# A change to a kernel

A Trainium2 kernel in raw Bass. Each change is traced through the code before it is run; then its result is given, and at the end why.

## The inputs

From the reference program:

~~~python
kernel_name = 'mk_xattn_ffn_d4_seqx_r8_65de11'
~~~

The reference program's inputs, by name, type and shape:

~~~text
x: float32 [2, 256, 512]
ctx_4096: float32 [2, 512, 512]
mask_1x1xSxS2_ff0: float32 [1, 1, 256, 512]
L0_xattn_x1_scale: float32 [1]
L0_xattn_x1_zp: float32 [1]
L0_xattn_x2_scale: float32 [1]
L0_xattn_x2_zp: float32 [1]
L0_ffn_qweight: int32 [8, 512, 16]
L0_ffn_lut4: float32 [512, 16]
L0_ffn_lut8: float32 [512, 256]
L0_ffn_bias: float32 [512]
L1_xattn_Wq_d: float32 [512, 64]
L1_xattn_W_qk: float32 [64, 512]
L1_xattn_Wkv_d: float32 [512, 32]
L1_xattn_Wv_u: float32 [32, 512]
L1_ffn_w_gate: float32 [1376, 512]
L1_ffn_w_up: float32 [1376, 512]
L1_ffn_w_down: float32 [512, 1376]
L1_ffn_s_gate: float32 [1]
L1_ffn_s_up: float32 [1]
L1_ffn_s_down: float32 [1]
L2_xattn_q_proj_w: float32 [4096, 512]
L2_xattn_k_proj_w: float32 [1024, 512]
L2_xattn_v_proj_w: float32 [1024, 512]
L2_xattn_o_proj_w: float32 [512, 4096]
L2_xattn_q_norm_w: float32 [128]
L2_xattn_k_norm_w: float32 [128]
L2_ffn_router_weight: float32 [64, 512]
L2_ffn_router_bias: float32 [64]
L2_ffn_expert_bias: float32 [64, 512]
L3_xattn_conv_w: float32 [1, 2, 7]
L3_xattn_bn_gamma: float32 [1]
L3_xattn_bn_beta: float32 [1]
L3_ffn_Wb: float32 [512, 512]
L3_ffn_bias: float32 [512]
L3_ffn_Wr: float32 [8, 512]
L3_ffn_A: float32 [8, 16, 512]
L3_ffn_Bm: float32 [8, 512, 16]
~~~

## The kernel

This version passes the check below. Parts that the changes do not touch are left out, as marked.

~~~python
from contextlib import ExitStack
import numpy as np
import concourse.bass as bass
from concourse import mybir
F32, BF16, I32, U16, F32R = mybir.dt.float32, mybir.dt.bfloat16, mybir.dt.int32, mybir.dt.uint16, mybir.dt.float32r
ALU = mybir.AluOpType
ACT = mybir.ActivationFunctionType
AX = mybir.AxisListType
P = 128
B, SEQ, D = 2, 256, 512
CTX = 512
TILES = B * SEQ // P
TPB = SEQ // P
KT = D // P
CTILES = B * CTX // P
# ... lines 16 to 19 left out
class Own:
    def __init__(self, engine, semaphore):
        self.engine, self.semaphore, self.count = engine, semaphore, 0
    def __call__(self, instruction):
        instruction.then_inc(self.semaphore, 1)
        self.count += 1
    def wait(self):
        self.engine.wait_ge(self.semaphore, self.count)
class Core:
    def __init__(self, nc, stack):
        self.nc, self.stack, self.norms, self.turned, self.label = nc, stack, 0, 0, ""
        self.used, self.stale = [], []
        sb = self.sbuf
        self.x = sb("x", [P, TILES, D], F32)
        self.xn = sb("xn", [P, TILES, D], F32)
        self.xnT = sb("xnT", [P, KT, TILES * P], F32)
        self.ctxT = sb("ctxT", [P, KT, B * CTX], F32)
        self.ident = sb("ident", [P, P], F32)
        self.ident16 = sb("ident16", [P, P], BF16)
        self.ones = sb("ones", [P, P], F32)
        self.minus_half = sb("minus_half", [P, 8], F32)
        self.stats = sb("stats", [P, TILES, 6], F32)
        self.meanvar = sb("meanvar", [P, TILES, 2], F32)
        self.varep = sb("varep", [P, TILES], F32)
        self.rstd = sb("rstd", [P, TILES], F32)
        bisection_buffers(self)
        self.bank = [stack.enter_context(nc.psum_tensor(f"bank{i}", [P, 512], F32)) for i in range(BANKS)]
        self.vown = Own(nc.vector, self.keep("vector_own"))
        self.pown = Own(nc.gpsimd, self.keep("gpsimd_own"))
        self.aown = Own(nc.scalar, self.keep("scalar_own"))
        self.variance_ready = self.keep("variance_ready")
        self.rstd_ready = self.keep("rstd_ready")
        self.xn_ready = self.keep("xn_ready")
        self.xnT_in_psum = self.keep("xnT_in_psum")
        self.down_psum = self.keep("down_psum")
        self.last_updated = self.keep("last_updated")
        self.down_scale = self.sbuf("down_scale", [P, TILES], F32)
        self.xnT_ready = self.keep("xnT_ready")
        self.x_loaded = self.keep("x_loaded")
        self.tile_variance = self.keep("tile_variance")
        self.tile_rstd = self.keep("tile_rstd")
        self.tile_xn = self.keep("tile_xn")
        self.tile_norms = 0
        self.ctxT_loaded = self.keep("ctxT_loaded")
    def sbuf(self, name, shape, dtype, stack=None, side="left"):
        return (stack or self.stack).enter_context(self.nc.sbuf_tensor(self.label + name, shape, dtype, side=side))
# ... lines 66 to 68 left out
    def begin(self, layer):
        self.label = layer.__name__ + "_"
# ... lines 71 to 74 left out
    def keep(self, name):
        return self.stack.enter_context(self.nc.semaphore(name))
def at(step, per, c):
    i, offset = step
    return per * offset + c if i is None else i * (2 * per) + (per * offset + c)
def after(step, steps=1):
    return step[0], step[1] + steps
def is_start(step):
    return step[0] is None and step[1] == 0
class LoopOwn:
    def __init__(self, engine, semaphore, i, per, base):
        self.engine, self.semaphore, self.i, self.per, self.base, self.count = engine, semaphore, i, per, base, 0
    def __call__(self, instruction):
        instruction.then_inc(self.semaphore, 1)
        self.count += 1
# ... lines 90 to 95 stand in the diff
    def __call__(self, instruction):
        instruction.then_inc(self.semaphore, 1)
        self.count += 1
    def wait(self):
        self.engine.wait_ge(self.semaphore, at(self.step, self.per, self.count))
# ... lines 101 to 103 left out
def norm_statistics(k):
    v = k.nc.vector
    for t in range(TILES):
        k.vown(v.bn_stats(k.stats[:, t, :], k.x[:, t, :]))
    k.vown.wait()
    for t in range(TILES):
        k.vown(v.bn_aggr(k.meanvar[:, t, :], k.stats[:, t, :]))
    k.vown.wait()
    v.tensor_scalar(k.varep[:, :], k.meanvar[:, :, 1], EPS, None, ALU.add).then_inc(k.variance_ready, 1)
def norm_rows(k, n, halves=None):
    v = k.nc.vector
    v.wait_ge(k.rstd_ready, n + 1)
    for t in range(TILES):
        to, source = k.xn[:, t, :], k.x[:, t, :]
        if halves is not None:
# ... lines 119 to 140 left out
def tile_norms_vector(k, n, ready=None):
    v, own = k.nc.vector, k.vown
    done = {}
    def stats(t):
        if ready is not None:
# ... lines 146 to 148 left out
    def aggregate(t):
        v.wait_ge(own.semaphore, done["s", t])
        own(v.bn_aggr(k.meanvar[:, t, :], k.stats[:, t, :]))
        done["a", t] = own.count
    def variance(t):
        v.wait_ge(own.semaphore, done["a", t])
        v.tensor_scalar(k.varep[:, t:t + 1], k.meanvar[:, t, 1:2], EPS, None, ALU.add).then_inc(k.tile_variance, 1)
    def rows(t):
# ... lines 157 to 176 left out
    v, own = k.nc.vector, k.vown
# ... lines 178 to 199 left out
class TernaryWeights:
    PIECES = [(GATE, f, P, INNER) for f in range(KT)] + [(UP, f, P, INNER) for f in range(KT)] + \
# ... lines 202 to 204 left out
    def __init__(self, k, stack, dram, scratch):
        sb = lambda name, shape, dtype: k.sbuf("tw_" + name, shape, dtype, stack)
        small = lambda name, shape, dtype: k.sbuf("tw_" + name, shape, dtype)
        self.dram, self.scratch = dram, scratch
        self.total = small("total", [P, len(self.PIECES)], F32)
        self.sums = small("sums", [P, 3], F32)
        self.bound = small("bound", [P, 2, 3], F32)
        self.winv = small("winv", [P, 3], F32)
        self.wscale = small("wscale", [P, 3], F32)
        self.scales = small("scales", [P, 3], F32)
        self.raw = sb("raw", [P, 2, PIECE], F32)
        self.rounded = sb("rounded", [P, 2, PIECE], BF16)
        names = ("scales_loaded", "zeroed", "summed", "total_psum", "totals_taken", "bounds_ready", "rounded_ready")
        self.scales_loaded, self.zeroed, self.summed, self.total_psum, self.totals_taken, self.bounds_ready, \
            self.rounded_ready = (k.keep("tw_" + x) for x in names)
        self.loaded = [k.keep(f"tw_loaded{p}") for p in range(2)]
        self.stored = [k.keep(f"tw_stored{p}") for p in range(2)]
# ... lines 222 to 225 left out
def ternary_load(k, i, loads_before):
    tw, sp = k.ternary, k.nc.sync
    w, f, rows, width = tw.PIECES[i]
# ... lines 229 to 245 left out
def ternary_sums_scalar(k, i):
    tw, a = k.ternary, k.nc.scalar
    _, _, rows, width = tw.PIECES[i]
# ... lines 249 to 252 left out
    a.activation(raw, raw, ACT.Abs, accum_out=tw.total[0:rows, i:i + 1]).then_inc(tw.summed, 1)
def ternary_sums_vector(k, i):
    tw, v = k.ternary, k.nc.vector
    _, _, rows, width = tw.PIECES[i]
# ... lines 257 to 264 left out
def ternary_bounds_vector(k, bank):
# ... lines 266 to 269 left out
        last = k.vown(v.tensor_reduce(tw.sums[:, w:w + 1], bank[:, tw.FIRST_OF[w]:tw.FIRST_OF[w + 1]], AX.X, ALU.add))
    k.vown.wait()
    v.engine_nop().then_inc(tw.totals_taken, 1)
    k.vown(v.tensor_scalar(tw.sums[:, :], tw.sums[:, :], 1.0 / (INNER * D), None, ALU.mult))
    k.vown.wait()
    k.vown(v.tensor_scalar(tw.bound[:, 0, :], tw.sums[:, :], EPS, None, ALU.add))
    k.vown(v.tensor_tensor(tw.wscale[:, :], tw.sums[:, :], tw.scales[:, :], ALU.mult))
    k.vown.wait()
    k.vown(v.reciprocal(tw.winv[:, :], tw.bound[:, 0, :]))
    k.vown(v.tensor_scalar(tw.bound[:, 1, :], tw.bound[:, 0, :], -1.0, None, ALU.mult))
    k.vown.wait()
# ... lines 281 to 284 left out
    for i, (w, f, rows, width) in enumerate(tw.PIECES):
# ... lines 286 to 296 left out
def ternary_round_sync(k):
    tw, sp = k.ternary, k.nc.sync
    count = len(tw.PIECES)
    def store(i):
        w, f, rows, width = tw.PIECES[i]
# ... lines 302 to 306 left out
        sp.dma_start(ternary_of(tw.scratch[w], w, f, rows, width, 3 * P), source).then_inc(tw.stored[n % 2], 16)
    sp.wait_ge(tw.summed, count)
# ... lines 309 to 317 left out
def layer0(k, dram):
# ... lines 319 to 323 left out
    PLANES, BITS = 4, 32
# ... lines 325 to 328 left out
    CODES = 2 ** PLANES
    OT = D // P
    with ExitStack() as s:
# ... lines 332 to 360 left out
        S_ = {x: k.sem(f"l0_{x}") for x in names}
# ... lines 362 to 364 left out
        with nc.Block(no_gpsimd_drain=True) as block:
            @block.sync
            def _(sp):
# ... lines 368 to 375 left out
                sp.dma_start(k.ctxT[:, :, :], dram["ctxT"].rearrange("(f p) r -> p f r", p=P)).then_inc(k.ctxT_loaded, 16)
# ... lines 377 to 379 left out
            def _(g):
# ... lines 381 to 414 left out
            def _(v):
# ... lines 416 to 419 left out
                def choose(o):
                    v.wait_ge(S_["leaves_ready"], o + 1)
                    if o in BY_POOL:
                        v.wait_ge(S_["leaves_pool"], list(BY_POOL).index(o) + 1)
                    left = tree[:, o % BUFFERS, :, :]
                    for level in range(1, PLANES):
                        step = 2 ** (level - 1)
                        count = CODES // 2 // (2 * step)
# ... lines 428 to 495 left out
            def _(a):
# ... lines 497 to 569 left out
            def _(pe):
# ... lines 571 to 668 left out
class ContextParts:
    def __init__(self, k, stack):
        self.parts = k.sbuf("context_parts", [P, 2, KT, B * CTX], F32R, stack, side="right")
        self.high, self.low = k.keep("context_high"), k.keep("context_low")
def context_split(k):
    c, g = k.context, k.nc.gpsimd
    for f in range(KT):
        g.tensor_copy(c.parts[:, 0, f, :], k.ctxT[:, f, :]).then_inc(c.high, 1)
        g.wait_ge(c.high, f + 1)
        g.tensor_tensor(c.parts[:, 1, f, :], k.ctxT[:, f, :], c.parts[:, 0, f, :], ALU.subtract).then_inc(c.low, 1)
class LatentWeights:
    def __init__(self, k, stack):
        sb = lambda name, shape, dtype: k.sbuf("l1_" + name, shape, dtype, stack)
        self.wq = sb("wq", [P, KT, 2 * LQ], F32)
        self.wkv = sb("wkv", [P, KT, P], F32)
        self.raw_v = sb("raw_v", [P, D], F32)
        self.raw_qk = sb("raw_qk", [P, HEADS1 * P], F32)
        self.wqk = sb("wqk", [P, 2, HEADS1 * P], F32R)
        self.wv = sb("wv", [P, D], F32R)
        self.keysT = sb("keysT", [P, B, CTX], F32R)
        self.qk_loaded, self.ctx_loaded, self.wq_loaded, self.wqk_high, self.wqk_low, self.wv_high, self.keys_psum, \
            self.keys_high = (k.keep("l1w_" + x) for x in ("qk_loaded", "ctx_loaded", "wq_loaded", "wqk_high", "wqk_low",
                                                           "wv_high", "keys_psum", "keys_high"))
# ... lines 692 to 703 left out
def layer1_attention(k, dram):
# ... lines 705 to 708 left out
    HEADS, HD = HEADS1, D // HEADS1
    SCALE = LKV ** -0.5
    QUADS = HEADS // 4
    UNITS = TILES * HEADS
# ... lines 713 to 718 left out
    with ExitStack() as s:
# ... lines 720 to 730 left out
        k.flags = k.xn[:, 3, :].bitcast(BF16).rearrange("p (j c) -> p j c", j=2)
# ... lines 732 to 735 left out
        S_ = {x: k.sem(f"l1a_{x}") for x in names}
        S, T, O, Q, X = k.bank[0:3], k.bank[3:5], k.bank[5], k.bank[6], k.bank[7]
        first = k.bank[0:2]
# ... lines 739 to 747 left out
        with nc.Block(no_gpsimd_drain=True) as block:
            @block.sync
            def _(sp):
# ... lines 751 to 753 left out
            def _(g):
# ... lines 755 to 760 left out
            def _(pe):
# ... lines 762 to 830 left out
                for b in range(B):
                    pe.wait_ge(k.xnT_ready, TILES * m + TPB * (b + 1))
                    rows = slice(b * SEQ, (b + 1) * SEQ)
# ... lines 834 to 865 left out
            def _(v):
# ... lines 867 to 920 left out
                counts = 0
# ... lines 922 to 965 left out
            def _(a):
# ... lines 967 to 971 left out
                def exponentials(u):
# ... lines 973 to 975 left out
                    a.activation(probs[:, u % 4, :], S[u % 3][:, :], ACT.Exp, bias=negmax[:, tile(u), head(u):head(u) + 1],
                                 accum_out=sums[:, tile(u), head(u):head(u) + 1]).then_inc(S_["probs_ready"], 1)
# ... lines 978 to 1012 left out
def layer1_ffn(k, dram):
# ... lines 1014 to 1020 left out
    with ExitStack() as s:
# ... lines 1022 to 1046 left out
        half = lambda h: slice(h * TPB, (h + 1) * TPB)
        G, U, T, O = k.bank[0:2], k.bank[2:4], k.bank[4:6], k.bank[6:8]
        with nc.Block(no_gpsimd_drain=True) as block:
            @block.sync
            def _(sp):
# ... lines 1052 to 1061 left out
            def _(g):
# ... lines 1063 to 1068 left out
            def _(a):
# ... lines 1070 to 1073 left out
                for t in range(TILES):
                    a.wait_ge(k.tile_xn, TILES * n + t + 1)
                    a.activation(t1[:, t, :], k.xn[:, t, :], ACT.Abs, accum_out=beta[:, t:t + 1]).then_inc(beta_ready, 1)
                x4T_copy(0)
                x4T_copy(1)
                def x8T_copy(t):
                    for half, (first, last) in enumerate(((0, 8), (8, IT))):
                        a.wait_ge(x8T_psum, 2 * t + half + 1)
                        rows = P if half == 0 else TAIL
# ... lines 1083 to 1108 left out
            def _(v):
# ... lines 1110 to 1190 left out
            def _(pe):
# ... lines 1192 to 1201 left out
                def turn8(t):
                    pe.wait_ge(x8_ready, t + 1)
                    for f in range(IT):
                        rows = P if f < IT - 1 else TAIL
                        half = f // 8
                        if f % 8 == 0 and t >= 1:
                            pe.wait_ge(x8T_ready, 2 * (t - 1) + half + 1)
# ... lines 1209 to 1226 left out
                def down(t):
# ... lines 1228 to 1231 left out
                    for f in range(IT):
                        rows = P if f < IT - 1 else TAIL
# ... lines 1234 to 1261 left out
class GroupWeights:
    def __init__(self, k, stack, dram):
        sb = lambda name, shape, dtype: k.sbuf("l2_" + name, shape, dtype, stack)
        self.sp = k.nc.sync
        self.ctxT2 = k.context.parts
        self.wq = sb("wq2", [P, 2, KT, GW2], F32R)
        self.wkv = sb("wkv2", [P, 2, KT, 2 * HD2], F32R)
        self.raw_kv = sb("raw_kv", [P, KT, 2 * HD2], F32)
        self.raw_q = sb("raw_qo", [P, KT, GW2], F32)
        self.wq_dram = dram["wqT"].rearrange("(f p) (g c) -> g p f c", p=P, c=GW2)
        self.wkv_dram = dram["wkvT"].rearrange("(f p) (g c) -> g p f c", p=P, c=2 * HD2)
        self.kv_loaded, self.q_loaded, self.kv_high, self.q_high, self.kv_low, self.q_low = (k.keep("l2w_" + x) for x in (
            "kv_loaded", "q_loaded", "kv_high", "q_high", "kv_low", "q_low"))
# ... lines 1275 to 1284 left out
        last = g.tensor_tensor(gw.wkv[:, 1, f:f + 2], gw.raw_kv[:, f:f + 2, :], gw.wkv[:, 0, f:f + 2], ALU.subtract)
# ... lines 1286 to 1290 left out
        last = g.tensor_tensor(gw.wq[:, 1, f], gw.raw_q[:, f, :], gw.wq[:, 0, f], ALU.subtract)
# ... lines 1292 to 1300 left out
def layer2_attention(k, dram):
    nc, n, gw = k.nc, k.tile_norms - 1, k.group_weights
    HEADS, GROUPS, HD, REP, GW = 32, GROUPS2, HD2, REP2, GW2
    STEPS = GROUPS * B
    UNITS = REP * TPB
    PAIRS = REP
    CHUNKS = 1 + TPB
    KV = CPB // 2
    COPIES = KV + TPB
# ... lines 1310 to 1320 stand in the diff
        wo = k.sbuf("wo2", [P, 2, REP, D], F32R, s)
        raw_o = gw.raw_q
        rows = k.xn
        k.flags = k.xn[:, 3, :].bitcast(BF16).rearrange("p (j c) -> p j c", j=2)
        masked = k.xnT[:, 0:2, :]
# ... lines 1326 to 1332 left out
        values = k.sbuf("values2", [P, 2, CTILES, HD], F32R, s)
# ... lines 1334 to 1337 left out
        probsT = k.sbuf("probsT2", [P, 2, 2, CPB, SEQ], F32R, s)
        statistics = k.stats[:, :, :].rearrange("p t s -> p (t s)")
        negmax, sums, inverse = (statistics[:, j * UNITS:(j + 1) * UNITS] for j in range(3))
        names = ("mask_loaded", "o_loaded", "o_high", "o_low", "xnT_psum", "xnT_high", "xnT_low",
                 "keyscale_ready", "stepped", "kv_psum", "q_psum", "rows_copied",
# ... lines 1343 to 1349 stand in the diff
        batch = lambda step: step[1] % B
        def group(step):
            i, offset = step
            return offset // 2 if i is None else i + offset // 2
        def kv_bank(step, j):
            return (S if is_start(step) else J)[j]
        def chunk_rows(step, c):
            return probs[:, 2, :] if is_start(step) and c == KEYS else rows[:, c, :]
        def added(step, c):
            return at(after(step), TPB, c)
        def headed(step, c):
            return at(after(step), 2, c)
        def turned(step, c):
            b, source = batch(step), R[:, :]
            if c == KEYS:
# ... lines 1365 to 1370 stand in the diff
                def load_o(group):
                    sp.dma_start(raw_o[:, :, :], wo_dram[group]).then_inc(S_["o_loaded"], 16)
                def spread_inverse(step):
                    sp.wait_ge(S_["inverse_ready"], at(step, 1, 1))
                    sp.dma_start(k.inverse_dram[:, :], inverse).then_inc(S_["inverse_stored"], 16)
                    sp.wait_ge(S_["inverse_stored"], at(step, 16, 16))
                    sp.dma_start(spread, k.inverse_dram.rearrange("q u -> (q u)").unsqueeze(0)
                                 .broadcast_to([P, P * UNITS])).then_inc(S_["spread_loaded"], 16)
                def run(step, last=False):
                    if step[1] % 2 == 1:
                        if not last:
                            sp.wait_ge(gw.kv_low, group(step) + 2)
                            gw.load_kv(group(step) + 2)
                        sp.wait_ge(gw.q_low, group(step) + 2)
                        load_o(group(step))
                        if not last:
                            sp.wait_ge(S_["o_low"], 2 * group(step) + 2)
                            gw.load_q(group(step) + 2)
                    spread_inverse(step)
# ... lines 1390 to 1397 left out
                run((None, 0))
                with sp.Fori(0, STEPS // 2 - 1) as i:
                    run((i, 1))
                    run((i, 2))
                run((None, STEPS - 1), last=True)
# ... lines 1403 to 1406 left out
            def _(g):
# ... lines 1408 to 1414 left out
                def o_weights_low(step, half):
                    heads = slice(half * REP // 2, (half + 1) * REP // 2)
                    if half == 0:
# ... lines 1418 to 1420 left out
                def norm(step, own, c):
                    g.wait_ge(S_["rows_copied"], at(step, COPIES, KV if c == KEYS else KV + c + 1))
                    g.sem_inc(S_["stepped"], 1)
# ... lines 1424 to 1430 left out
                def scale_heads(step, j):
                    heads = slice(2 * j, 2 * j + 2)
# ... lines 1433 to 1436 left out
                    factors = spread.rearrange("p (q u) -> p u q", u=UNITS)[:, 2 * TPB * j:2 * TPB * (j + 1), :]
                    g.tensor_tensor(now, now, factors, ALU.mult).then_inc(S_["mix_scaled"], 1)
                    g.wait_ge(S_["out_added"], added(after(step, -1), TPB))
                    g.wait_ge(S_["mix_scaled"], at(step, 2, j + 1))
                    g.sem_inc(S_["stepped"], 1)
                    g.tensor_copy(headsT[:, 0, heads, :], mixed[:, heads, :]).then_inc(S_["heads_high"], 1)
# ... lines 1443 to 1459 stand in the diff
                        return
# ... lines 1461 to 1467 stand in the diff
                g.sem_inc(S_["heads_low"], 2)
                own = StepOwn(g, S_["gpsimd_steps"], start, 2 * CHUNKS)
                tile_norm_gpsimd(k, n, 2)
# ... lines 1471 to 1481 stand in the diff
            @block.tensor
            def _(pe):
                def product(out, stationary, moving, half=None):
                    count = len(stationary)
                    tiles = range(count) if half is None else range(count)[half * count // 2:(half + 1) * count // 2]
                    for f in tiles:
                        for x, (a, b) in enumerate(PARTS):
                            last = pe.matmul(out, stationary[f][a], moving[f][b], start=f == 0 and x == 0,
                                             stop=f == count - 1 and x == 2)
                    return last
                def project_kv(step, j, h):
                    if j == 0 and h == 0:
                        pe.wait_ge(gw.kv_low, group(step) + 1)
                    if h == 0 and step[0] is None and step[1] == 1:
                        pe.wait_ge(S_["rows_copied"], KV + j + 1)
                    elif h == 0:
                        pe.wait_ge(S_["rows_copied"], at(after(step, -1), COPIES, KV + j + 1))
                        pe.wait_ge(S_["out_added"], added(after(step, -3), j + 1))
# ... lines 1500 to 1505 left out
                def project_q(step, t, half):
                    if half == 0 and t == 0:
                        pe.wait_ge(gw.q_low, group(step) + 1)
                    if half == 0 and not is_start(step):
                        pe.wait_ge(S_["values_low"], at(step, KV, t + 1))
                    token = (batch(step) * TPB + t) * P
                    if half == 0 and is_start(step):
                        pe.wait_ge(k.last_updated, t + 1)
                        pe.wait_ge(S_["xnT_low"], t + 1)
                    last = product(J[t][:, :],
                                   [[xnT2[:, a, f, token:token + P] for a in range(2)] for f in range(KT)],
                                   [[wq[:, b, f, :] for b in range(2)] for f in range(KT)], half)
                    if half == 1:
                        last.then_inc(S_["q_psum"], 1)
                def project_out(step, t, half, drained=None):
                    if t == 0:
                        pe.wait_ge(S_["o_low"], 2 * group(step) + half + 1)
                        pe.wait_ge(S_["heads_low"], headed(step, half + 1))
                    if half == 0 and drained is not None:
                        pe.wait_ge(S_["rows_copied"], at(drained, COPIES, KV + t + 1))
                    elif half == 0:
                        pe.wait_ge(S_["out_added"], added(after(step, -1), t + 1))
                    token = t * P
                    last = product(J[t][:, :],
                                   [[headsT[:, a, h, token:token + P] for a in range(2)] for h in range(REP)],
                                   [[wo[:, x, h, :] for x in range(2)] for h in range(REP)], half)
                    if half == 1:
                        last.then_inc(S_["out_psum"], 1)
# ... lines 1534 to 1541 left out
                def scores(step, u):
                    h, q = u // TPB, u % TPB
                    if not is_start(step) or u >= 2:
                        pe.wait_ge(S_["max_ready"], at(step, UNITS, u - 1))
# ... lines 1546 to 1553 left out
                def turn_probs(step, u):
                    if not is_start(step) or u >= 2:
                        pe.wait_ge(S_["probsT_low"], at(step, UNITS, u - 1))
                    pe.wait_ge(S_["exp_ready"], at(step, UNITS, u + 1))
# ... lines 1558 to 1561 left out
                def mix(step, p):
                    if not is_start(step) or p >= 1:
                        pe.wait_ge(S_["mix_copied"], at(step, PAIRS, p))
                    pe.wait_ge(S_["probsT_low"], at(step, UNITS, 2 * p + 2))
# ... lines 1566 to 1569 left out
                def fill(step, u, first, last):
                    following, before = after(step), after(step, -1)
# ... lines 1572 to 1586 left out
                    if not first:
                        drained = None if last else following
                        if u == 5:
                            project_out(before, 0, 0, drained)
                        if u == 6:
                            project_out(before, 0, 1, drained)
                        if u == 7:
                            project_out(before, 1, 0, drained)
                            project_out(before, 1, 1, drained)
                def run(step, first=False, last=False):
                    following, before = after(step), after(step, -1)
                    for u in range(UNITS):
                        fill(step, u, first, last)
                        turn_probs(step, u)
                        if u + 2 < UNITS:
                            scores(step, u + 2)
                        elif not last:
                            scores(following, u + 2 - UNITS)
                        if u == 0 and not first:
                            mix(before, PAIRS - 1)
                        if u == 2:
                            mix(step, 0)
                        if u == 5:
                            mix(step, 1)
                        if u == 6:
                            mix(step, 2)
                        if not last and u in (4, 5, 6):
                            turn_rows(following, TURNS[u - 4])
                start, final = (None, 0), (None, STEPS - 1)
# ... lines 1616 to 1622 left out
                pe.sem_inc(S_["kv_psum"], 1)
# ... lines 1624 to 1649 left out
            def _(a):
                def sum_squares(c, h, source):
                    return a.activation(squares[:, h, :], source, ACT.Square,
                                        accum_out=ssq[:, c, h:h + 1])
# ... lines 1654 to 1675 left out
                def rowsT_high(step, c):
                    a.wait_ge(S_["rowsT_psum"], at(step, CHUNKS, TURNS.index(c) + 1))
# ... lines 1678 to 1682 left out
                def exponentials(step, u):
                    a.wait_ge(S_["max_ready"], at(step, UNITS, u + 1))
                    if u >= 3:
                        a.wait_ge(S_["probsT_psum"], at(step, UNITS, u - 2))
                    elif not is_start(step):
                        a.wait_ge(S_["probsT_psum"], at(step, UNITS, min(u - 1, 0)))
                    a.activation(probs[:, u % 3, :], masked[:, u % 2, :], ACT.Exp, bias=negmax[:, u:u + 1],
                                 scale=-1.0, accum_out=sums[:, u:u + 1]).then_inc(S_["exp_ready"], 1)
                def probsT_high(step, u):
                    p = u // 2
                    a.wait_ge(S_["probsT_psum"], at(step, UNITS, u + 1))
# ... lines 1694 to 1697 left out
                def copy_mixed(step, p):
                    a.wait_ge(S_["mix_psum"], at(step, PAIRS, p + 1))
                    a.wait_ge(S_["heads_low"], headed(after(step, -1), p // 2 + 1))
# ... lines 1701 to 1714 left out
                def run(step, first=False, last=False):
                    following, before = after(step), after(step, -1)
                    odd = step[1] % 2 == 1
                    for u in range(UNITS):
                        if u == 1 and not first:
                            copy_mixed(before, PAIRS - 1)
                        if not last:
                            if u in (2, 3):
                                copy_kv(following, u - 2)
                            if u == 4:
                                copy_q(following, 0)
                            if u in (5, 6, 7):
                                rowsT_high(following, TURNS[u - 5])
                            if u == 5:
                                copy_q(following, 1)
                        if u in (3, 6, 7):
                            copy_mixed(step, (3, 6, 7).index(u))
                        if u + 1 < UNITS:
                            exponentials(step, u + 1)
                        elif not last:
                            exponentials(following, 0)
                        probsT_high(step, u)
                        if odd and u == 1:
                            o_weights_high(step)
                        if not odd and u == 4:
                            kv_weights_high(group(step) + 1)
                        if not odd and u in (5, 6):
                            q_weights_high(group(step) + 1, u - 5)
                start, final = (None, 0), (None, STEPS - 1)
# ... lines 1744 to 1760 left out
                run(start, first=True)
                with a.Fori(0, STEPS // 2 - 1) as i:
                    run((i, 1))
                    run((i, 2))
                run(final, last=True)
                copy_mixed(final, PAIRS - 1)
            @block.vector
            def _(v):
# ... lines 1769 to 1773 left out
                def rowsT_low(step, c):
                    v.wait_ge(S_["rowsT_high"], at(step, CHUNKS, TURNS.index(c) + 1))
# ... lines 1776 to 1781 left out
                def maximum(step, u):
                    v.wait_ge(S_["scores_psum"], at(step, UNITS, u + 1))
                    if not is_start(step) or u >= 2:
                        v.wait_ge(S_["exp_ready"], at(step, UNITS, u - 1))
                    v.sem_inc(S_["stepped"], 1)
                    v.tensor_tensor_reduce(masked[:, u % 2, :], S[u % 2][:, :], mask[:, u % TPB, :], -1.0, 3.4e38,
                                           ALU.add, ALU.min, negmax[:, u:u + 1]).then_inc(S_["max_ready"], 1)
                def invert(step):
                    v.wait_ge(S_["exp_ready"], at(step, UNITS, UNITS))
                    v.wait_ge(S_["heads_low"], headed(after(step, -1), 2))
                    v.reciprocal(inverse, sums).then_inc(S_["inverse_ready"], 1)
                def probsT_low(step, u):
                    p = u // 2
                    v.wait_ge(S_["probsT_high"], at(step, UNITS, u + 1))
                    columns = slice(u % 2 * P, (u % 2 + 1) * P)
                    v.tensor_tensor(probsT[:, 1, p % 2, :, columns], T[u % 2][:, :].rearrange("p (c q) -> p c q", c=CPB),
                                    probsT[:, 0, p % 2, :, columns], ALU.subtract).then_inc(S_["probsT_low"], 1)
                def add_out(step, t):
                    v.wait_ge(S_["out_psum"], at(step, TPB, t + 1))
                    tile = batch(step) * TPB + t
# ... lines 1802 to 1816 stand in the diff
                            rowsT_low(following, TURNS[u - 5])
                        if u + 1 < UNITS:
                            maximum(step, u + 1)
                        elif not last:
                            maximum(following, 0)
                        if not last:
                            if u in (2, 3):
                                values_low(following, u - 2)
                            if u == 5:
# ... lines 1826 to 1842 stand in the diff
                    v.tensor_tensor(xnT2[:, 1, :, t * P:(t + 1) * P], T[t % 2][:, :].rearrange("p (f c) -> p f c", f=KT),
                                    xnT2[:, 0, :, t * P:(t + 1) * P], ALU.subtract).then_inc(S_["xnT_low"], 1)
                def last_update(t):
                    v.wait_ge(k.down_psum, t + 1)
                    v.scalar_tensor_tensor(k.x[:, t, :], J[t - TPB][:, :], k.down_scale[:, t:t + 1], k.x[:, t, :],
# ... lines 1848 to 1851 left out
                turned_low(0)
                last_update(3)
                turned_low(1)
                tile_rows_vector(k, n, 2)
                tile_variance_vector(k, 3)
# ... lines 1857 to 1891 stand in the diff
    k.found = k.sbuf("found", [P, CTILES], I32)
# ... lines 1893 to 1898 stand in the diff
def row_tile(ctxT, r):
    return ctxT[:, r // B, r % B * CTX:(r % B + 1) * CTX]
def bisection_start_count(k, own, j):
    own.wait()
    for r in (2 * j, 2 * j + 1):
        own(k.nc.vector.tensor_scalar(k.flags[:, r % 2], row_tile(k.ctxT, r), 0.0, 0.0, ALU.is_ge, ALU.add,
                                      accum_out=k.counts[:, r:r + 1]))
def bisection_start_update(k, own):
    v = k.nc.vector
    bit, mask = k.bits[:, 0, :], k.bits[:, 1, :]
    own(v.memset(k.set_bit[:, :], -1))
    own(v.memset(bit, 2 ** 30))
    own.wait()
    own(v.tensor_scalar(k.flip[:, :], k.counts[:, :], float(TOPK), None, ALU.is_lt))
    own(v.tensor_scalar(k.candidate[:, :], k.set_bit[:, :], 1, None, ALU.logical_shift_right))
    own.wait()
    own(v.tensor_scalar(mask, k.flip[:, :], -1.0, None, ALU.mult))
    own.wait()
    own(v.tensor_scalar(k.found[:, :], mask, 31, None, ALU.logical_shift_left))
    own(v.tensor_tensor(mask, mask, k.candidate[:, :], ALU.bitwise_xor))
# ... lines 1919 to 1921 left out
    own(v.tensor_tensor(k.candidate[:, :], k.found[:, :], mask, ALU.bitwise_or))
FRONT_COUNTS = 2
def first_flags(k):
    return k.xnT[:, 0, :].bitcast(BF16).rearrange("p (j c) -> p j c", j=2)
def bisection_count(k, own, j, flags=None):
    own.wait()
# ... lines 1928 to 1941 stand in the diff
    own.wait()
    if piece == 0:
        for j in two:
            own(v.tensor_scalar(k.flags[:, j], row[j], limit[:, r + j:r + j + 1], 0.0, ALU.is_gt, ALU.add,
                                accum_out=k.above[:, r + j:r + j + 1]))
    if piece == 1:
        for j in two:
            own(v.tensor_scalar(row[j][:, SEQ:2 * SEQ], row[j][:, 0:SEQ], limit[:, r + j:r + j + 1], None, ALU.is_equal))
        own(v.tensor_scalar(k.left[:, r:r + 2], k.above[:, r:r + 2], -1.0, float(TOPK), ALU.mult, ALU.add))
    if piece == 2:
        for j in two:
            own(v.tensor_tensor_scan(row[j][:, 0:SEQ], row[j][:, SEQ:2 * SEQ], row[j][:, SEQ:2 * SEQ], 0.0, ALU.add, ALU.max))
    if piece == 3:
        for j in two:
            own(v.scalar_tensor_tensor(row[j][:, SEQ:2 * SEQ], row[j][:, 0:SEQ], k.left[:, r + j:r + j + 1],
                                       row[j][:, SEQ:2 * SEQ], ALU.is_le, ALU.mult))
    if piece == 4:
        for j in two:
# ... lines 1960 to 1965 stand in the diff
    own.wait()
    own(v.scalar_tensor_tensor(k.enough[:, :], k.counts[:, :], float(TOPK), k.flip[:, :], ALU.is_ge, ALU.not_equal))
    own.wait()
    own(v.tensor_tensor(k.set_bit[:, :], k.enough[:, :], bit, ALU.mult))
    own.wait()
    own(v.tensor_tensor(k.found[:, :], k.found[:, :], k.set_bit[:, :], ALU.bitwise_or))
    own(v.tensor_scalar(k.bits[:, :, :], k.bits[:, :, :], 1, None, ALU.logical_shift_right))
    own.wait()
    own(v.tensor_tensor(k.candidate[:, :], k.found[:, :], lower, ALU.bitwise_or))
TAPS = 7
HALF = TAPS // 2
def tail(k, dram):
# ... lines 1978 to 1985 left out
    with ExitStack() as s:
# ... lines 1987 to 2031 left out
        S_ = {x: k.sem(f"tail_{x}") for x in names}
# ... lines 2033 to 2036 left out
        with nc.Block(no_gpsimd_drain=True) as block:
            @block.sync
            def _(sp):
# ... lines 2040 to 2057 left out
            def _(g):
# ... lines 2059 to 2069 left out
            def _(pe):
# ... lines 2071 to 2111 left out
                for j, (blk, c) in enumerate((blk, c) for blk in (1, 0, 2) for c in range(2)):
                    first, end = max(0, 1 - blk), min(KT, KT + 1 - blk)
# ... lines 2114 to 2157 left out
                for t in range(TILES):
                    pe.matmul(last_bank(t)[:, :], lowT[:, t * P:(t + 1) * P], bm[:, :],
                              start=False, stop=True, skip_group_check=True).then_inc(S_["out_psum"], 1)
            @block.vector
            def _(v):
# ... lines 2163 to 2311 left out
                for t in range(TILES):
                    v.wait_ge(S_["out_psum"], t + 1)
                    v.tensor_tensor(k.x[:, t, :], last_bank(t)[:, :], k.x[:, t, :], ALU.add).then_inc(S_["x_done"], 1)
            @block.scalar
            def _(a):
# ... lines 2317 to 2336 left out
                for b in range(B):
                    for branch in range(BRANCHES):
                        a.wait_ge(S_["parts_ready"], 2 * b + branch + 1)
                        for f in range(KT):
                            last = a.activation(gated[:, branch, f, b, :], parts[:, branch, f, b, :], ACT.Copy,
                                                accum_out=features[:, 1, f, branch, b:b + 1])
# ... lines 2343 to 2359 left out
def build(nc, dram, out):
# ... lines 2361 to 2363 left out
    with ExitStack() as stack:
        k = Core(nc, stack)
        k.inverse_dram = inverse
        def run(*layers):
            for layer in layers:
                k.begin(layer)
                layer(k, dram)
# ... lines 2371 to 2412 left out
        for row in range(P):
# ... lines 2414 to 2422 left out
def kernel(**inputs):
# ... lines 2424 to 2429 left out
    for name, a in layout({n: _np.asarray(v) for n, v in inputs.items()}).items():
        arrays[f"in_{name}"] = a
        dram[name] = nc.dram_tensor(f"in_{name}", a.shape, _mybir.dt.from_np(a.dtype), kind="ExternalInput").ap()
# ... lines 2433 to 2435 left out
~~~

## The check

Each version is built for the chip and then run in the instruction-level simulator with its race detector on. The run must end, and the outputs must be finite and agree with the reference within bounds. A version can fail by a data race, a semaphore race, a deadlock, NaN or inf, wrong values, a read of memory that it has not written, or a refusal by the build. The simulator fills memory that was never written with NaN and refuses most reads of bytes that still belong to an earlier tile.

## Change 1, to the kernel above

~~~diff
--- before.py
+++ after.py
@@ -90,6 +90,15 @@
     def wait(self):
         value = self.base + self.count
         self.engine.wait_ge(self.semaphore, value if self.i is None else self.i * self.per + value)
+class Steps:
+    def __init__(self, engine, semaphore, step, per, first):
+        self.engine, self.semaphore, self.step, self.per, self.count = engine, semaphore, step, per, first
+    def __call__(self, instruction):
+        instruction.then_inc(self.semaphore, 1)
+        self.count += 1
+    def wait(self, but=0):
+        if self.step[0] is not None or self.count > but:
+            self.engine.wait_ge(self.semaphore, at(self.step, self.per, self.count - but))
 class StepOwn:
     def __init__(self, engine, semaphore, step, per):
         self.engine, self.semaphore, self.step, self.per, self.count = engine, semaphore, step, per, 0
@@ -1310,11 +1319,13 @@
     SCALE = HD ** -0.5
     KEYS = TPB
     TURNS = (KEYS, 0, 1)
-    CHOICE = {STEPS - 2: (0,), STEPS - 1: (2, 4, 6)}
-    OWN_START, OWN_STEP = BISECT_PER_ROUND - 2 * FRONT_COUNTS, 2 * BISECT_PER_ROUND
-    OWN_AT = {x: OWN_START + OWN_STEP * x for x in (0, 1, 2, STEPS - 3, STEPS - 2)}
-    OWN_AT[STEPS - 1] = OWN_AT[STEPS - 2] + BISECT_PER_ROUND + CHOICE_COUNT
-    OWN_END = OWN_AT[STEPS - 1] + 3 * CHOICE_COUNT
+    COUNTS_AT = (0, 3, 5, 8, 10, 13, 15, 18, 20)
+    HALF_ROUNDS = COUNTS_AT[-1] // HALF_ROWS
+    SEARCHED = 2 * (BITS - 2)
+    WHOLE, REST = divmod(SEARCHED, HALF_ROUNDS)
+    LOOPS = (WHOLE - 1) // 2
+    CHOICE = {STEPS - 4 + j: 2 * j for j in range(4)}
+    CHOICE_AT = (0, 1, 2, 3, 5)
     with ExitStack() as s:
         ctxT2, wq, wkv = gw.ctxT2, gw.wq, gw.wkv
         xnT2 = k.sbuf("xnT2", [P, 2, KT, TILES * P], F32R, s)
@@ -1343,7 +1354,7 @@
                  "gpsimd_steps", "rows_normed", "rowsT_psum", "rowsT_high", "rowsT_low", "values_high",
                  "values_low", "scores_psum", "max_ready", "exp_ready", "inverse_ready", "inverse_stored", "spread_loaded",
                  "probsT_psum", "probsT_high", "probsT_low", "mix_psum", "mix_copied", "mix_scaled", "heads_high",
-                 "heads_low", "out_psum", "out_added", "bisection")
+                 "heads_low", "out_psum", "out_added", "rows_counted", "search_updated", "choice")
         S_ = {x: k.sem(f"l2a_{x}") for x in names}
         S, T, V, R, J = k.bank[0:2], k.bank[2:4], k.bank[4], k.bank[5], k.bank[6:8]
         wo_dram = dram["woT"].rearrange("(g h p) c -> g p h c", p=P, h=REP)
@@ -1365,6 +1376,13 @@
                 return [keysT[:, part, b * CTX:(b + 1) * CTX] for part in range(2)], source
             return ([queriesT[:, part, :, c * P:(c + 1) * P] for part in range(2)],
                     source.rearrange("p (h q) -> p h q", h=REP))
+        def half_rounds(step):
+            i, offset = step
+            return HALF_ROUNDS if i is not None or offset < WHOLE else REST if offset == WHOLE else 0
+        def search_steps(j):
+            return BEGIN_STEPS + UPDATES * (2 + j)
+        def half_of(step, j):
+            return (HALF_ROUNDS * step[1] + j) % 2
         with nc.Block(no_gpsimd_drain=True) as block:
             @block.sync
             def _(sp):
@@ -1443,17 +1461,26 @@
                     g.wait_ge(S_["heads_high"], at(step, 2, j + 1))
                     g.tensor_tensor(headsT[:, 1, heads, :], mixed[:, heads, :], headsT[:, 0, heads, :], ALU.subtract)\
                      .then_inc(S_["heads_low"], 1)
+                def updates(step, j):
+                    return Steps(g, S_["search_updated"], step, UPDATES * HALF_ROUNDS, search_steps(j))
+                def update_half(step, j):
+                    if j < half_rounds(step):
+                        g.wait_ge(S_["rows_counted"], at(step, COUNTS_AT[-1], HALF_ROWS * (2 + j)))
+                        search_update(k, updates(step, j), half_of(step, j), step[1] == WHOLE and j >= REST - 2)
                 def run(step, first=False, last=False):
                     following, before = after(step), after(step, -1)
                     odd = step[1] % 2 == 1
                     own = StepOwn(g, S_["gpsimd_steps"], following, 2 * CHUNKS)
                     if not first:
+                        update_half(before, 4)
                         scale_heads(before, 0)
                         scale_heads(before, 1)
+                    update_half(step, 0)
                     if odd:
                         o_weights_low(step, 0)
                     if not last:
                         norm(following, own, KEYS)
+                    update_half(step, 1)
                     if odd:
                         o_weights_low(step, 1)
                     if last:
@@ -1461,7 +1488,9 @@
                     norm(following, own, 0)
                     if not odd:
                         kv_weights_low(step)
+                    update_half(step, 2)
                     norm(following, own, 1)
+                    update_half(step, 3)
                     if not odd:
                         q_weights_low(step)
                 start = (None, 0)
@@ -1471,11 +1500,17 @@
                 norm(start, own, KEYS)
                 tile_norm_gpsimd(k, n, 3)
                 norm(start, own, 0)
+                search_begin(k, Steps(g, S_["search_updated"], start, UPDATES * HALF_ROUNDS, 0))
+                search_update(k, updates(start, -2), 0, False)
                 norm(start, own, 1)
+                g.wait_ge(S_["rows_counted"], HALF_ROWS)
+                search_update(k, updates(start, -1), 1, False)
                 run(start, first=True)
-                with g.Fori(0, STEPS // 2 - 1) as i:
+                with g.Fori(0, LOOPS) as i:
                     run((i, 1))
                     run((i, 2))
+                for x in range(2 * LOOPS + 1, STEPS - 1):
+                    run((None, x))
                 run((None, STEPS - 1), last=True)
                 for j in range(2):
                     scale_heads((None, STEPS - 1), j)
@@ -1802,15 +1837,11 @@
                     v.tensor_tensor(k.x[:, tile, :], J[t][:, :], k.x[:, tile, :], ALU.add).then_inc(S_["out_added"], 1)
                 def run(step, first=False, last=False):
                     following, before = after(step), after(step, -1)
-                    own = LoopOwn(v, S_["bisection"], step[0], 2 * OWN_STEP, OWN_AT[step[1]])
-                    pairs = CHOICE.get(step[1], ())
-                    pieces = [(r, piece) for r in pairs for piece in range(CHOICE_PIECES)]
-                    chosen_from = 4 if step[1] == STEPS - 2 else 0 if pairs else UNITS
+                    rows = HALF_ROWS * half_rounds(step)
+                    own = Steps(v, S_["rows_counted"], step, COUNTS_AT[-1], HALF_ROWS)
                     for u in range(UNITS):
                         if u:
                             probsT_low(step, u - 1)
-                        elif not first:
-                            probsT_low(before, UNITS - 1)
                         if u == UNITS - 1:
                             invert(step)
                         if not last and u in (6, 7):
@@ -1826,17 +1857,16 @@
                                 rowsT_low(following, KEYS)
                         if not first and u == 7:
                             add_out(before, 0)
-                        if u < chosen_from:
-                            bisection_count(k, own, u % 4)
-                            if u % 4 == 3:
-                                bisection_update(k, own)
-                        else:
-                            units = UNITS - chosen_from
-                            at_u = [(x - chosen_from) * len(pieces) // units for x in (u, u + 1)]
-                            for r, piece in pieces[at_u[0]:at_u[1]]:
-                                choose_piece(k, own, r, piece)
+                        for x in range(*(min(c, rows) for c in COUNTS_AT[u:u + 2])):
+                            j, row = divmod(x, HALF_ROWS)
+                            if row == 0:
+                                v.wait_ge(S_["search_updated"], at(step, UPDATES * HALF_ROUNDS, search_steps(j - 1)))
+                            row_count(k, own, HALF_ROWS * half_of(step, j) + row)
+                        if step[1] in CHOICE and u in CHOICE_AT:
+                            choose_piece(k, choosing, CHOICE[step[1]], CHOICE_AT.index(u))
                     if not first:
                         add_out(before, 1)
+                    probsT_low(step, UNITS - 1)
                 start, final = (None, 0), (None, STEPS - 1)
                 def turned_low(t):
                     v.wait_ge(S_["xnT_high"], t + 1)
@@ -1857,35 +1887,37 @@
                 v.wait_ge(S_["mask_loaded"], 48)
                 v.scalar_tensor_tensor(keyscale[:, 0:1], weights[:, 0:1], SCALE, weights[:, 1:2], ALU.mult, ALU.mult)\
                  .then_inc(S_["keyscale_ready"], 1)
-                own = LoopOwn(v, S_["bisection"], None, 2 * OWN_STEP, 0)
+                own, choosing = Steps(v, S_["rows_counted"], start, COUNTS_AT[-1], 0), Own(v, S_["choice"])
                 values_low(start, 0)
                 values_low(start, 1)
                 tile_rows_vector(k, n, 3)
                 rowsT_low(start, KEYS)
-                for j in range(FRONT_COUNTS, 4):
-                    bisection_count(k, own, j, first_flags(k))
+                for r in range(HALF_ROWS, CTILES):
+                    row_count(k, own, r, first_flags(k))
                 rowsT_low(start, 0)
                 turned_low(2)
                 turned_low(3)
                 own.wait()
                 maximum(start, 0)
                 rowsT_low(start, 1)
-                bisection_update(k, own)
                 v.sem_inc(S_["out_added"], TPB)
                 run(start, first=True)
-                with v.Fori(0, STEPS // 2 - 2) as i:
+                with v.Fori(0, LOOPS) as i:
                     run((i, 1))
                     run((i, 2))
-                run((None, STEPS - 3))
-                run((None, STEPS - 2))
+                for x in range(2 * LOOPS + 1, STEPS - 1):
+                    if x in CHOICE:
+                        v.wait_ge(S_["search_updated"], search_steps(SEARCHED) - 2)
+                    run((None, x))
                 run(final, last=True)
-                probsT_low(final, UNITS - 1)
                 for t in range(TPB):
                     add_out(final, t)
                 v.wait_ge(S_["out_added"], TPB * (STEPS + 1))
-                v.wait_ge(S_["bisection"], OWN_END)
+                choosing.wait()
 TOPK = 154
-BISECT_PER_ROUND = 8 + 5
+BITS = 31
+HALF_ROWS = 4
+UPDATES, BEGIN_STEPS = 4, 2
 def bisection_buffers(k):
     k.flip = k.sbuf("flip", [P, CTILES], F32)
     k.counts = k.sbuf("counts", [P, CTILES], F32)
@@ -1893,6 +1925,9 @@
     k.candidate = k.sbuf("candidate", [P, CTILES], I32)
     k.bits = k.sbuf("bits", [P, 2, CTILES], I32)
     k.enough = k.sbuf("enough", [P, CTILES], F32)
+    k.sign = k.sbuf("sign", [P, CTILES], F32)
+    k.signed_bit = k.sbuf("signed_bit", [P, CTILES], F32)
+    k.move = k.sbuf("move", [P, CTILES], I32)
     k.set_bit = k.sbuf("set_bit", [P, CTILES], I32)
     k.above = k.sbuf("above", [P, CTILES], F32)
     k.left = k.sbuf("left", [P, CTILES], F32)
@@ -1928,14 +1963,10 @@
     for r in (2 * j, 2 * j + 1):
         own(k.nc.vector.tensor_scalar((k.flags if flags is None else flags)[:, r % 2], row_tile(k.ctxT, r), k.candidate[:, r:r + 1].bitcast(F32), 0.0,
                                       ALU.is_gt, ALU.add, accum_out=k.counts[:, r:r + 1]))
-def bisection_rounds(k, rounds):
-    for _ in range(rounds):
-        for j in range(4):
-            bisection_count(k, k.vown, j)
-        bisection_update(k, k.vown)
-    k.vown.wait()
-CHOICE_PIECES = 5
-CHOICE_COUNT = 2 + 3 + 2 + 2 + 2
+def row_count(k, own, r, flags=None):
+    own.wait(but=1)
+    own(k.nc.vector.tensor_scalar((k.flags if flags is None else flags)[:, r % 2], row_tile(k.ctxT, r), k.candidate[:, r:r + 1].bitcast(F32), 0.0,
+                                  ALU.is_gt, ALU.add, accum_out=k.counts[:, r:r + 1]))
 def choose_piece(k, own, r, piece):
     v, two, limit = k.nc.vector, (0, 1), k.found[:, :].bitcast(F32)
     row = [row_tile(k.ctxT, r + j) for j in two]
@@ -1960,6 +1991,22 @@
             own(v.tensor_tensor(row[j][:, 0:SEQ], k.flags[:, j, 0:SEQ], row[j][:, SEQ:2 * SEQ], ALU.add))
 def chosen(k, b):
     return k.ctxT[:, :, b * CTX:b * CTX + SEQ]
+def search_begin(k, own):
+    g, tested = k.nc.gpsimd, 2.0 ** (BITS - 2)
+    own(g.tensor_scalar(k.sign[:, :], k.flip[:, :], -2.0, 1.0, ALU.mult, ALU.add))
+    own(g.tensor_scalar(k.signed_bit[:, :], k.flip[:, :], -2.0 * tested, tested, ALU.mult, ALU.add))
+def search_update(k, own, half, last):
+    g, rows = k.nc.gpsimd, slice(HALF_ROWS * half, HALF_ROWS * (half + 1))
+    bit, move = (k.sign if last else k.signed_bit)[:, rows], k.move[:, rows]
+    own.wait()
+    own(g.tensor_scalar(k.above[:, rows], k.counts[:, rows], float(TOPK), 0.0 if last else -0.5, ALU.is_ge, ALU.add))
+    own.wait()
+    own(g.tensor_tensor(move, k.above[:, rows], bit, ALU.mult))
+    if not last:
+        own.wait()
+        own(g.tensor_scalar(bit, bit, 0.5, None, ALU.mult))
+    own.wait()
+    own(g.tensor_tensor((k.found if last else k.candidate)[:, rows], k.candidate[:, rows], move, ALU.add))
 def bisection_update(k, own):
     v = k.nc.vector
     bit, lower = k.bits[:, 0, :], k.bits[:, 1, :]
~~~

### Trace

1. The diff in order.
   - Adds `Steps`, a counter whose `wait(but)` uses `at(step, per, count - but)`.
   - `CHOICE`/`OWN_*` are replaced by `COUNTS_AT`, `HALF_ROUNDS`, `SEARCHED`, `WHOLE`, `REST`, `LOOPS` and `CHOICE_AT`.
   - Semaphore `bisection` becomes `rows_counted`, `search_updated` and `choice`.
   - Adds `half_rounds`, `search_steps` and `half_of`.
   - GpSimd gets `updates` and `update_half` at five places of `run`, a prologue with `search_begin` and two updates, and a loop shortened to `LOOPS` with a static tail.
   - Vector gets `row_count` in place of `bisection_count`/`bisection_update`. `probsT_low(step, UNITS - 1)` moves to the end of `run`, and loops and final waits change.
   - Constants `BITS`, `HALF_ROWS`, `UPDATES, BEGIN_STEPS`; buffers `sign`, `signed_bit`, `move`; functions `row_count`, `search_begin`, `search_update`.

2. Numbers. `fill` and `COUNTS_AT` imply `UNITS` = 8, so REP = 4. With 32 heads, GROUPS = 8 and STEPS = 16. `HALF_ROUNDS` = 20 // 4 = 5, `SEARCHED` = 2 * 29 = 58, `divmod(58, 5)` = (11, 3), `LOOPS` = 5. The loop covers steps 1 to 10, the static tail 11 to 14, then 15. Half rounds: 11 steps of 5 plus 3 in step 11 give 58. `CHOICE` = {12: 0, 13: 2, 14: 4, 15: 6}. Sync, PE and ACT still loop 7 times over steps 1 to 14. `at` gives the same absolute values for (i, 1) and (None, 11), so the different loop lengths agree.

3. Does the parity of `half_of` survive the loop? The real step is 1 + 2i or 2 + 2i, and 5 * 2i is even. The half chosen from `step[1]` is therefore the real one.

4. Is the moved `probsT_low` still in its old position? Before, `probsT_low(before, 7)` opened u = 0 of the next run, directly after the previous `add_out(before, 1)`. Now it directly follows `add_out(before, 1)` in its own run. The final one precedes the last `add_out` calls as before. The sequence on Vector is the same.

5. Are `counts` and `candidate` guarded between Vector and GpSimd? `row_count` of half round j starts after `search_updated` >= `search_steps(j - 1)` = 2 + 4(1 + j), which is the end of update j - 2, the last user of that half. In the other direction the update waits for `rows_counted` >= 4(2 + j). The front count of rows 4 to 7 leaves 4, and step 0, j = 0 leaves 8, which is the value awaited. Flag buffers alternate with r % 2, and `wait(but=1)` orders the write two rows back. Both halves are disjoint columns. This closes.

6. Are the new operands legal? `search_update` runs on GpSimd and touches only SBUF. The addition of `candidate` and `move` has both inputs and its output as I32; the Trainium skill, GPSIMD Engine Reference, says such an add is an exact wrapping integer add. `sign` and `signed_bit` are written in `search_begin` before use. `flip` comes from an earlier layer's `bisection_start_update`. Growth is three 8-column tiles, so space is no issue.

7. Can the prologue meet its counts? `search_begin` raises `search_updated` to 2. Update -2 starts at `search_steps(-2)` = 2 and ends at 6. Update -1 starts at 6 and ends at 10. Step 0, j = 0 starts at `search_steps(0)` = 10. It agrees.

8. Steady state: each non-last update has four increments (`above`, `move`, `bit`, `candidate`), and `UPDATES` is 4. Step s begins at 20s + 10. In loop i = 2, offset 1, step 5: `at` gives 2 * 40 + 20 + 10 = 110, and the true count is 2 + 4(2 + 25) = 110. Step 10 ends at 230.

9. Is there a cycle between Vector and GpSimd within a step? At u = 1 Vector reaches x = 4 and needs the previous step's update 3; x = 8 at u = 3 (j = 2) needs update 0, and so on. More exactly, j = 1 needs the update two half rounds back, update 4 of the previous step, which GpSimd issues first in its run, after Vector's u = 7 counts. j = 2 needs update 0, placed after `scale_heads(before, 1)`, whose last mix copy is ACT's at u = 1. No printed wait turns this round.

10. The final updates. In step 11 `half_rounds` is 3 and `last` is `step[1] == WHOLE and j >= REST - 2`, so j = 1 and j = 2 are last.
   - j = 0: starts at 220 + 10 = 230, four increments, ends at 234.
   - j = 1: `search_steps(1)` = 14, start 234. With `last` true the branch `if not last: own.wait(); own(g.tensor_scalar(bit, ...))` is skipped. The increments are `above` 235, `move` 236, `found` 237.
   - j = 2: a new `Steps` with `search_steps(2)` = 18, base 220 + 18 = 238. Its first statement in `search_update` is `own.wait()`, with but = 0 and count 18 > 0, so `g.wait_ge(search_updated, 238)`.

11. Does something else bring the semaphore from 237 to 238? The name occurs in `updates`, in `search_begin`'s `Steps` and in waits; only GpSimd increments it. `update_half` issues updates in order, and the next increment is the one behind this wait. The value stays 237, so GpSimd never passes.

12. Does the Vector side's constant contradict this? Its wait before the choice is `search_steps(58) - 2` = 242 - 2 = 240. The total of increments, were all executed, is 2 + 58 * 4 + 2 * 3 = 240. That constant allows for two short updates, while the starting base of the second short update does not allow for the first. The disagreement is therefore real.

13. Consequence: GpSimd stops in step 11 before `norm(following, own, 1)`. Vector enters step 12 only after the wait for 240, so it also stops, there at the latest. PE, ACT and sync run dry of `rows_normed`, `heads_low` and similar.

14. Remaining places: `choose_piece` uses `above` and `found` only after the 240 wait. `choosing.wait()` matches `Own` counts. Neither is reached. No earlier race was found in steps 4 to 9, and semaphore increments come from one engine each on the new semaphores.

15. Forecast: the unmet wait for 238 with the value at 237 is certain on every schedule and comes first. The kernel is expected to hang in step 11.

Verdict before the run: it deadlocks (chance of passing: 3 in 100).

### Result

The version was refused by the build.

~~~text
AssertionError: tensor_tensor on nc.gpsimd: an integer mult needs in0, in1 and out of one dtype, got dt.float32, dt.float32 and dt.int32 (neuron-cc: NCC_EBIR028 "Integer TensorTensor operation mult requires matching dtypes for all operands"); convert first, or use nc.vector.tensor_tensor
  line 2417, in run: layer(k, dram)
  line 1424, in layer2_attention: @block.gpsimd
  line 1504, in _: search_update(k, updates(start, -2), 0, False)
  line 2004, in search_update: own(g.tensor_tensor(move, k.above[:, rows], bit, ALU.mult))
~~~

## Trying a fix

The build refuses the product `move = k.above * bit` in `search_update`, reached from `search_update(k, updates(start, -2), 0, False)`: on GpSimd an integer product by `tensor_tensor` needs one dtype, while `above` and `signed_bit` are F32 and `move` is I32. Step 6 of the trace checked only the integer addition. A repair must form the product in F32 and convert it before that addition; `k.above` can hold it, since nothing else reads that half then. The conversion makes a full update five increments, so `UPDATES` must follow. Behind it stands the fault of step 10: a last update skips one increment, 237 against 238. Halving `sign` there as well is harmless, because each half uses it once, and makes every update equal. The final wait then loses its `- 2`.

~~~diff
--- before.py
+++ after.py
@@ -1908,5 +1908,5 @@
                 for x in range(2 * LOOPS + 1, STEPS - 1):
                     if x in CHOICE:
-                        v.wait_ge(S_["search_updated"], search_steps(SEARCHED) - 2)
+                        v.wait_ge(S_["search_updated"], search_steps(SEARCHED))
                     run((None, x))
                 run(final, last=True)
@@ -1918,5 +1918,5 @@
 BITS = 31
 HALF_ROWS = 4
-UPDATES, BEGIN_STEPS = 4, 2
+UPDATES, BEGIN_STEPS = 5, 2
 def bisection_buffers(k):
     k.flip = k.sbuf("flip", [P, CTILES], F32)
@@ -2002,8 +2002,8 @@
     own(g.tensor_scalar(k.above[:, rows], k.counts[:, rows], float(TOPK), 0.0 if last else -0.5, ALU.is_ge, ALU.add))
     own.wait()
-    own(g.tensor_tensor(move, k.above[:, rows], bit, ALU.mult))
-    if not last:
-        own.wait()
-        own(g.tensor_scalar(bit, bit, 0.5, None, ALU.mult))
+    own(g.tensor_tensor(k.above[:, rows], k.above[:, rows], bit, ALU.mult))
+    own.wait()
+    own(g.tensor_copy(move, k.above[:, rows]))
+    own(g.tensor_scalar(bit, bit, 0.5, None, ALU.mult))
     own.wait()
     own(g.tensor_tensor((k.found if last else k.candidate)[:, rows], k.candidate[:, rows], move, ALU.add))
~~~

The product is now all F32 and the addition all I32. The converted values are powers of two, one or zero, so conversion is exact. Sixty updates of five plus two give 302, which is `search_steps(58)`; the second last update starts at 297, the true count. Left-out lines, the build's view of the converting `tensor_copy`, and a race or wrong value hidden so far remain risks, but the printed waits close. Chance of passing: 77 in 100.

The patched version passed the check.

The pass confirms that the patch cures the fault for the check; no run tested the count changes alone, and the patched version was not run on a chip. It gives up nothing of the change, at one more GpSimd instruction in each full update and two more in each last one. Corrections: "A repair must form the product in F32" is too strong, since the message also offers `nc.vector.tensor_tensor`; "checked only the integer addition" holds of dtypes alone; "the second last update starts at 297" fits the last update, the one before starts at 292; the converted values may also be negative.

## Why change 1 failed

The builder's rule, taken from the message, is that an integer mult by `tensor_tensor` on GpSimd needs both inputs and the output of one dtype. Before the change the comparable product ran on Vector: `own(v.tensor_tensor(k.set_bit[:, :], k.enough[:, :], bit, ALU.mult))` takes an F32 and an I32 input into an I32 output, and that version built. Moving the arithmetic to `nc.gpsimd` lost this freedom.

On a chip. The build refuses this version, so no program exists and nothing reaches a chip.

The trace in hindsight. Step 6 went wrong. It asked "Are the new operands legal?" but, of the dtypes, examined only those of the final addition of `candidate` and `move`, and passed over the mult that writes `move`. The declarations of `k.above`, `k.signed_bit` and `k.move` show the mixed dtypes; the one-dtype rule itself comes from the message.

Steps 10 to 12 recount correctly: `search_updated` would stay one short of the third update's wait in step 11. The build stopped before that could matter, and that hang was not run. Step 15 is therefore wrong in saying that the unmet wait comes first, and the verdict in forecasting a deadlock: the refusal comes first. In the patched version each update raises the semaphore by five, so the second update of step 11 ends at 292 + 5 = 297, which is what the third awaits.

Step 9 first says x = 4 needs the previous step's update 3; that is what j = 0 needs. It then correctly gives update 4 for j = 1.

To carry over. When a change moves arithmetic to `nc.gpsimd`, list the dtypes of in0, in1 and out for every `tensor_tensor`, the mult as well as the add, before counting semaphores. A build refusal comes before any hang that the same code also holds.
